# A change to a kernel

A Trainium2 kernel in raw Bass. Each change is traced through the code before it is run; then its result is given, and at the end why.

## The inputs

From the reference program:

~~~python
kernel_name = 'mk_xattn_ffn_d1_seqx_r4_8e1ab7'
~~~

The reference program's inputs, by name, type and shape:

~~~text
x: float32 [64, 256, 256]
ctx_1024: float32 [64, 120, 256]
L0_xattn_Wq: float32 [256, 256]
L0_xattn_bq: float32 [256]
L0_xattn_Wk: float32 [256, 256]
L0_xattn_bk: float32 [256]
L0_xattn_Wv: float32 [256, 256]
L0_xattn_bv: float32 [256]
L0_xattn_ln_gamma: float32 [256]
L0_xattn_ln_beta: float32 [256]
L0_ffn_gate_w: float32 [16, 256]
L0_ffn_expert_w: float32 [16, 256, 256]
L0_ffn_expert_b: float32 [16, 256]
~~~

## The kernel

This version passes the check below. Parts that the changes do not touch are left out, as marked.

~~~python
from contextlib import ExitStack
import concourse.bass as bass
from concourse import mybir
F32 = mybir.dt.float32
F32R = mybir.dt.float32r
BF16 = mybir.dt.bfloat16
I32 = mybir.dt.int32
U32 = mybir.dt.uint32
ALU = mybir.AluOpType
ACT = mybir.ActivationFunctionType
AX_X = mybir.AxisListType.X
P = 128
NB, S, D = 64, 256, 256
SC = 120
NH = 16
E = 16
NT = S // P
KC = D // P
# ... lines 19 to 33 stand in the diff
TILES = TOK // P + BINS
SPARE = (BINS + 1) * REGION
ROWS = SPARE + BINS * P
PAD_ID = TOK
OUT_ROWS = TOK + TILES * P
DUMP = TILES * P
BUMP = DUMP + 2 * E * P
LEAD, FILLS = 12, 34
V = 24
PAIRS = V // 2
FILL = TILES // FILLS
WHOLE_PAIRS = TOK // P // 2
TRIPS = (WHOLE_PAIRS + BINS) // PAIRS
MIXED = PAIRS - BINS
# ... lines 48 to 53 left out
QUAD = 32
# ... lines 55 to 62 left out
class Batch:
# ... lines 64 to 69 left out
    def exists(self):
        return 0 <= self.c < NB
    def times(self, k, plus=0):
        return k * self.c + plus
    def uses(self, bufs, k):
        return k * (self.c // bufs + 1)
    def buf(self, bufs):
        return self.c % bufs
def settle(eng, passed):
    eng.sem_inc(passed, 1)
def dense_steps(step, low, high):
    for s in range(low, high):
        step(Batch(s))
def expert_bodies(eng, body, k, peel_first=0, peel_last=0):
    for i in range(peel_first):
        body(k, i)
    with eng.Fori(peel_first, TRIPS - peel_last) as i:
        body(k, i)
    for i in range(TRIPS - peel_last, TRIPS):
        body(k, i)
def pair_number(k, i, j):
    return i * PAIRS + (k * TRIPS * PAIRS + j)
def mixed_pair(i, j):
    return isinstance(i, int) and i == TRIPS - 1 and MIXED <= j < PAIRS
def rows_loaded(k, i, j):
    n = j % PAIRS
    each_pass = 32 * TRIPS - 16 * (n >= MIXED)
# ... lines 97 to 104 stand in the diff
    return i * 32 + (32 * (j // PAIRS) + k * each_pass)
def first_trip(i):
    return isinstance(i, int) and i == 0
def table_reader(nc, eng, table, column, max_val):
    regs = [eng.alloc_register(f"column{column}_{n}") for n in range(V)]
    def read(k, i):
        count = min(P - i * V, V) if isinstance(i, int) else V
        row = column * 2 + k
        eng.load(regs[0:count], table[row:row + 1, bass.ds(i * V, count)])
        return [nc.snap(r, min_val=0, max_val=max_val[k]) for r in regs[0:count]]
# ... lines 115 to 121 stand in the diff
            return ctx.enter_context(nc.sbuf_tensor(name, shape, dt))
        def ps(name, shape, dt=F32):
            return ctx.enter_context(nc.psum_tensor(name, shape, dt))
        def sem(name):
            return ctx.enter_context(nc.semaphore(name))
# ... lines 127 to 130 left out
        before = sb("before", [P, P], BF16)
# ... lines 132 to 134 left out
        id_step = sb("id_step", [P, NT], I32)
# ... lines 136 to 138 left out
        expert_at = sb("expert_at", [1, E], I32)
# ... lines 140 to 157 left out
        pad_facts = sb("pad_facts", [P, 2, E, ROW - D])
        y = sb("y", [P, V, D])
# ... lines 160 to 171 left out
        rows = sb("rows", [P, 4, NT, ROW_PITCH])
        h2_t = sb("h2_t", [P, KC, NT, P])
        st = sb("st", [P, 3, 2, NT, 3])
        lnv = sb("lnv", [P, 3, NT])
# ... lines 176 to 185 stand in the diff
        cnt_i = sb("cnt_i", [P, 2, E], I32)
        cnt_f = sb("cnt_f", [P, 2, E])
        tiles_i = sb("tiles_i", [P, 2, E], I32)
        tiles_f = sb("tiles_f", [P, 2, E])
        over = sb("over", [P, 2, BINS])
        left_i = sb("left_i", [P, 2, BINS], I32)
# ... lines 192 to 197 left out
        table = sb("table", [4, P], I32)
# ... lines 199 to 203 left out
        mixed_at = sb("mixed_at", [P, 2, BINS], I32)
# ... lines 205 to 207 left out
        base_of = sb("base_of", [P, 4])
        there = sb("there", [P, 4])
        own_bump = sb("own_bump", [P, TILES])
        bump = sb("bump", [P, TILES])
        slack = sb("slack", [P, 1])
        last = sb("last", [P, BINS])
        row_in = sb("row_in", [P, V, FULL])
        row_flat = row_in[:].rearrange("p v r -> p (v r)")
# ... lines 216 to 222 stand in the diff
        wkv_head, wkv_rest = [b[:].rearrange("p b t c n -> p (b t c n)")[:, 0:KC * 2 * D]
                              .rearrange("p (c n) -> p c n", c=KC) for b in (row_head, row_rest)]
        new_rows = q_t[:, 0, 0, :]
# ... lines 226 to 233 left out
        logits = ps_mg[:, D:D + NT * E].rearrange("p (t e) -> p t e", e=E)
# ... lines 235 to 238 left out
        YB = len(ps_y)
# ... lines 240 to 297 left out
        s_h2t = sem("h2_t_copied")
        s_pg = sem("logits_ready")
        s_sc = sem("scores_copied")
# ... lines 301 to 313 stand in the diff
        s_prk = sem("ranks_ready")
        s_pick = sem("rank_picked")
        s_pos = sem("positions_ready")
# ... lines 317 to 324 left out
        s_in = [sem(f"row_pair_loaded{n}") for n in range(PAIRS)]
        s_in0 = sem("first_row_tile_loaded")
# ... lines 327 to 331 left out
        s_loc0 = sem("first_second_position_step")
# ... lines 333 to 335 left out
        s_mixed_loc = sem("mixed_second_position_step")
# ... lines 337 to 342 left out
        s_loc = sem("second_position_step")
        s_sum2 = sem("pair_rows_summed")
        s_put = [sem(f"pair_rows_put{n}") for n in range(PAIRS)]
# ... lines 346 to 354 left out
        def group(g):
# ... lines 356 to 358 left out
        def _(sp):
# ... lines 360 to 382 left out
            def prepare_experts(step):
                if step == SUM_STEP + 1:
                    sp.wait_ge(s_less, 2)
                    sp.dma_start(be_dram.rearrange("(p m) -> p m", p=P), be_less[:, 1]).then_inc(s_ebd, 16)
                for n in pieces(step - 4, 1):
# ... lines 388 to 390 left out
                if step in (LEAD - 4, LEAD - 3):
                    q = step - (LEAD - 4)
                    spare = bins[0][SPARE + 4 * q * P:SPARE + 4 * (q + 1) * P, :].rearrange("(j p) d -> p j d", p=P)
                    sp.dma_start(spare[:, :, 0:D], zeros[:, 0:D].unsqueeze(1).to_broadcast([P, 4, D])
                                 ).then_inc(s_init, 16)
                    sp.dma_start(spare[:, :, D:ROW], pad_facts[:, 1, 4 * q:4 * q + 4, :]).then_inc(s_init, 16)
                if step == 0:
                    sp.wait_ge(s_const, 2)
                    ends = bins[0][REGION:REGION + MIDDLES, :].rearrange("(r n) d -> n r d", n=REGION)[0:P]
                    sp.dma_start(ends[:, :, 0:D], zeros[:, 0:D].unsqueeze(1).to_broadcast([P, BINS, D])
                                 ).then_inc(s_init, 16)
                    sp.dma_start(ends[:, :, D:ROW], pad_facts[:, 0, BINS:2 * BINS, :]).then_inc(s_init, 16)
            def fill_second(n):
# ... lines 404 to 410 stand in the diff
                if nxt.exists():
                    load(nxt)
# ... lines 413 to 416 left out
            dense_steps(step, 0, NB)
# ... lines 418 to 429 left out
            def rows_of(k, i):
                firsts = first_rows(k, i)
                if isinstance(i, int) and i == TRIPS - 1:
                    firsts = firsts + [f for m in mixed_rows(k) for f in (m, None)]
                return firsts
            def load_first(k, i):
                def load_pair(firsts, j):
                    for t in range(1 if mixed_pair(i, j) else 2):
                        sp.dma_start(row_in[:, 2 * j + t, D:FULL], bins[k][bass.ds(firsts[2 * j + t], P), :]
                                     ).then_inc(s_in[j], 16)
                if first_trip(i):
                    sp.load(second_pair_regs, table[0:1, 2:4])
                    load_pair([None, None] + [nc.snap(r, min_val=0, max_val=ROWS - P) for r in second_pair_regs], 1)
                firsts = rows_of(k, i)
                for j in range(2 if first_trip(i) else 0, PAIRS):
                    if not first_trip(i):
                        sp.wait_ge(s_put[j], put_count(k, i, j))
                    load_pair(firsts, j)
            def load_second(k, i):
                firsts = rows_of(k, i)
                if first_trip(i):
                    for j in range(PAIRS):
                        sp.wait_ge(s_put[j], put_count(1, 0, j))
                for j in range(PAIRS):
                    if not first_trip(i):
# ... lines 455 to 461 stand in the diff
                sp.wait_ge(s_put[j], put_count(2, 0, j))
        @block.gpsimd
        def _(pool):
            steps = [0]
            def done(ins):
                steps[0] += 1
                ins.then_inc(s_step, 1)
                pool.wait_ge(s_step, steps[0])
            done(pool.memset(ident[:], 0.0))
            pool.affine_select(out=ident[:], in_=ident[:], compare_op=ALU.not_equal, fill=1.0, base=0,
                               pattern=[[-1, P]], channel_multiplier=1).then_inc(s_ident, 1)
# ... lines 473 to 475 left out
            done(pool.affine_select(out=before[:], in_=ones_bf[:], compare_op=ALU.is_gt, fill=0.0, base=0,
                                    pattern=[[1, P]], channel_multiplier=-1))
            done(pool.affine_select(out=not_before[:], in_=ones_bf[:], compare_op=ALU.is_ge, fill=0.0, base=0,
                                    pattern=[[-1, P]], channel_multiplier=1))
            def context_rest(b):
                pool.wait_ge(s_chead, b.times(1, 1))
                if b.c >= 2:
                    pool.wait_ge(s_pkv, (b - 2).times(1, 1))
                pool.tensor_tensor(c_rest[:, b.buf(2)], c_sb[:, b.buf(4)],
                                   c_head[:, b.buf(2)].bitcast(F32),
                                   ALU.subtract).then_inc(s_crest, 1)
            context_rest(Batch(0))
# ... lines 488 to 492 left out
            pool.affine_select(out=mask, in_=mask, compare_op=ALU.is_ge, fill=0.0, base=G - 1,
                               pattern=[[0, KC], [G, P // G], [0, G]], channel_multiplier=-1).then_inc(s_mask, 1)
# ... lines 495 to 499 left out
            base = bin_base[:].rearrange("p t c (r o) -> p t c r o", o=2)
            for t in range(NT):
                done(pool.iota(base[:, t, 0, :, 0], [[-REGION, BINS]], base=1 - REGION, channel_multiplier=0,
                               allow_small_or_imprecise_dtypes=True))
                done(pool.iota(base[:, t, 0, :, 1], [[REGION, BINS]], base=REGION, channel_multiplier=0,
                               allow_small_or_imprecise_dtypes=True))
            done(pool.memset(shift[:, 1, 0:1], 0.0))
            done(pool.iota(own_bump[:], [[P, TILES]], base=BUMP, channel_multiplier=1,
                           allow_small_or_imprecise_dtypes=True))
            done(pool.iota(expert_at[:], [[D, E]], base=0, channel_multiplier=0))
            done(pool.iota(shift[:, 1, 1:E + 1].rearrange("p (q o) -> p q o", o=2), [[P, BINS], [0, 2]], base=P,
                           channel_multiplier=0, allow_small_or_imprecise_dtypes=True))
            steps_of = floor_step[:].rearrange("p (r o) -> p r o", o=2)
            for o, sign in enumerate((1, -1)):
                done(pool.iota(steps_of[:, :, o], [[sign * REGION, BINS]], base=sign * REGION, channel_multiplier=0,
# ... lines 515 to 517 left out
            done(pool.iota(id_step[:], [[0, NT]], base=4 * S, channel_multiplier=0))
            done(pool.memset(rows[:, :, :, D:ROW_PITCH], 0.0))
# ... lines 520 to 523 left out
            ids = rows[:].bitcast(I32)[:, :, :, ID_COL]
            pool.iota(ids, [[S, 4], [1, NT]], base=0, channel_multiplier=NT).then_inc(s_const, 1)
            pool.wait_ge(s_beta, 16)
            def make_pads():
# ... lines 528 to 535 stand in the diff
                          channel_multiplier=1).then_inc(s_const, 1)
            def add_slab(n):
# ... lines 538 to 543 left out
            def add_bias(g):
# ... lines 545 to 549 left out
                pool.dma_start(we[:, :, group(g)],
                               be_dram[group(g)].partition_broadcast(P).unsqueeze(1).to_broadcast([P, KC, GROUP * D]),
                               accum_op=ALU.add).then_inc(s_fold[g % 2], 16)
            def subtract_heads(g):
                pool.wait_ge(s_wminus, GROUP * (g + 1))
                pool.dma_start(we[:, :, group(g)], we_minus, accum_op=ALU.add).then_inc(s_wrest, 16)
            def shift_of_x1(b):
                pool.wait_ge(s_rstd[2], b.times(1, 1))
                pool.tensor_tensor(rows[:, b.buf(4), :, S_COL], sigma[:], st[:, 2, b.buf(2), :, 1],
                                   ALU.subtract).then_inc(s_shift, 1)
            def step(s):
# ... lines 561 to 578 stand in the diff
                    if f.c >= 4:
# ... lines 580 to 590 stand in the diff
                    for t in range(NT):
                        pool.indirect_dma_start(
                            out=bins[0], in_=r[:, t, 0:ROW],
                            out_offset=bass.IndirectOffsetOnAxis(
                                ap=r[:, t, POS_COL:POS_COL + 1].bitcast(I32), axis=0),
# ... lines 596 to 602 left out
            dense_steps(step, 0, NB + 3)
            pool.wait_ge(s_prefill, 2 * 16 * FILLS)
            def put(k, i):
                for j in range(PAIRS):
                    first = first_trip(i) and j == 0
                    if not first:
                        pool.wait_ge(s_sum2, pair_number(k, i, j) + 1)
                        settle(pool, s_passed)
                    last = isinstance(i, int) and i == TRIPS - 1
                    for t in range(2 * j, 2 * j + (1 if last and j >= MIXED - 1 else 2)):
                        if first:
# ... lines 614 to 620 stand in the diff
            expert_bodies(pool, put, 1, peel_first=1, peel_last=1)
        @block.tensor
        def _(pe):
# ... lines 624 to 695 left out
            def gate_halves(b):
# ... lines 697 to 702 left out
                pe.wait_ge(s_q, (b + 2).times(2, 1) if (b + 2).exists() else 2 * NB)
                for t in range(NT):
                    for c in range(KC):
                        at = (t * KC + c) * QUAD
# ... lines 707 to 709 left out
            def gate(b):
                pe.wait_ge(s_lt, b.times(1, 1))
                pe.wait_ge(s_m, (b + 2).times(1, 1) if (b + 2).exists() else NB)
# ... lines 713 to 737 left out
            def step(s):
# ... lines 739 to 772 left out
            def transpose_tile(j, t, bank):
                for c in range(KC):
                    at = D + c * P
# ... lines 776 to 778 left out
            def transpose_rows(k, i, j):
                pe.wait_ge(s_in[j % PAIRS], rows_loaded(k, i, j))
# ... lines 781 to 787 left out
            def offsets(k, i):
                at = places(k, i)
                if isinstance(i, int) and i == TRIPS - 1:
                    pe.load(expert_regs, expert_at[:])
                    at = at + [nc.snap(r, min_val=0, max_val=(E - 1) * D) for r in expert_regs]
# ... lines 793 to 813 left out
            def first_pair(k, at, bank):
# ... lines 815 to 823 left out
                products_tile(0, 0, at, first_y[0]).then_inc(s_py0, 1)
# ... lines 825 to 827 left out
                products_tile(0, 1, at, first_y[1]).then_inc(s_py, 1)
            def multiply(k, i):
                at = first_at if first_trip(i) else offsets(k, i)
# ... lines 831 to 850 left out
        def _(act):
# ... lines 852 to 860 left out
            def inverse_root(n, b):
# ... lines 862 to 866 left out
                if n == 2:
                    if b.c >= 4:
                        act.wait_ge(s_row[b.buf(4)], (b - 4).uses(4, 32))
                    act.activation(sigma[:], lnv[:, n, :], ACT.Exp, scale=0.5)
                    of = rows[:, b.buf(4), :, RSTD_COL]
                act.activation(of, lnv[:, n, :], ACT.Exp, scale=-0.5).then_inc(s_rstd[n], 1)
            def copy_q(b, dc):
                act.wait_ge(s_pq, b.times(2, dc + 1))
                if dc == 0 and (b.c >= 1):
                    act.wait_ge(s_patt, (b - 1).times(1, 1))
                if b.c == 0:
# ... lines 878 to 883 stand in the diff
                    r = rows[:, b.buf(4), t, :]
                    a = act.activation(r[:, 0:D], x1[:, b.buf(2), t, :], ACT.Identity, bias=r[:, S_COL:S_COL + 1])
# ... lines 886 to 910 left out
            def step(s):
                p, b, f, nxt = s - 1, s - 2, s - 3, s + 1
                if f.exists():
                    copy_logit_halves(f)
                if s.exists():
# ... lines 916 to 918 left out
                if nxt.exists():
                    inverse_root(0, nxt)
                if b.exists():
                    inverse_root(2, b)
# ... lines 923 to 928 stand in the diff
                    copy_h2_t(b)
                if nxt.exists():
                    normalise_x(nxt)
                if s.exists():
                    copy_q(s, 1)
                if s.exists() and (s + 2).exists():
# ... lines 935 to 947 left out
            dense_steps(step, -1, NB + 3)
# ... lines 949 to 954 left out
            for t, landed in enumerate((s_in0, s_in[0])):
                at = nc.snap(first_regs[t], min_val=0, max_val=ROWS - P)
                act.dma_start(row_in[:, t, D:FULL], bins[0][bass.ds(at, P), :]).then_inc(landed, 16)
            def head_rows(k, i, j):
                number = pair_number(k, i, j)
                act.wait_ge(s_prt, number + 1)
                if not (isinstance(number, int) and number < RB):
# ... lines 962 to 974 stand in the diff
                if mixed_pair(i, j):
                    act.wait_ge(s_weights, k * BINS // 2 + (j - MIXED) // 2 + 1)
                    for o in range(2):
                        a = act.activation(bank[:, o, :], bank[:, o, :], ACT.Relu,
# ... lines 979 to 988 stand in the diff
            def first_pairs(k):
                number = pair_number(k, 0, 0)
                act.wait_ge(s_prt0, k + 1)
                if k == 1:
                    act.wait_ge(s_py, number + 1 - RB)
                act.activation(row_head[:, 0, 0], first_rt[0][:, 0], ACT.Copy).then_inc(s_rhead0, 1)
# ... lines 995 to 1003 stand in the diff
                    head_rows(k, 0, 1)
# ... lines 1005 to 1024 stand in the diff
                    weigh(k, TRIPS - 1, j)
        @block.vector
        def _(dve):
            dve.memset(eps[:], EPS).then_inc(s_zero, 1)
            dve.memset(idle[:].bitcast(U32), 0).then_inc(s_zero, 1)
            def moments(n, b, src):
                dve.bn_stats(st[:, n, b.buf(2)].rearrange("p t m -> p (t m)"),
                             src.rearrange("p t d -> p d t")).then_inc(s_mv[n], 1)
            def mean_shift(n, b):
# ... lines 1034 to 1064 stand in the diff
                                  onehot[:, b.buf(2)].rearrange("p t c e -> p (t c) e"),
                                  ALU.mult).then_inc(s_pick, 1)
            def place(b):
# ... lines 1068 to 1070 left out
                with nc.allow_low_precision(reason="one whole number of each sum is not zero"):
                    dve.tensor_reduce(rows[:, b.buf(4), :, POS_COL:RANK_COL + 1].bitcast(I32),
                                      picked[:].rearrange("p (t c) e -> p t c e", t=NT), AX_X, ALU.add,
# ... lines 1074 to 1084 left out
            def mask_ktv(b):
# ... lines 1086 to 1088 left out
                dve.tensor_tensor(kvm[:].rearrange("p c n -> p (c n)"), ktv,
                                  head_mask[:].rearrange("p c n -> p (c n)"), ALU.mult).then_inc(s_m, 1)
# ... lines 1091 to 1108 left out
            def centre_gate():
                dve.wait_ge(s_gsum, 1)
                dve.scalar_tensor_tensor(out=wg_centred[:, :, 0:E], in0=ps_fold[:, 0:E].unsqueeze(1).to_broadcast([P, KC, E]),
                                         scalar=1.0 / D, in1=wg[:], op0=ALU.mult, op1=ALU.add).then_inc(s_gfold, 1)
            def bias_less_sums():
                dve.wait_ge(s_slab, 16 * (SLABS - 1))
                dve.wait_ge(s_be_in, 16)
                dve.tensor_reduce(w_sums[:], slab_sum, AX_X, ALU.add).then_inc(s_wsum, 1)
                dve.wait_ge(s_wsum, 1)
                dve.tensor_tensor(be_less[:, 0], be_in[:], w_sums[:], ALU.subtract).then_inc(s_less, 1)
                dve.wait_ge(s_less, 1)
                dve.tensor_scalar(be_less[:, 1], be_less[:, 0], 1.0 / D, None, ALU.mult).then_inc(s_less, 1)
            def step(s):
                p, b, f, nxt = s - 1, s - 2, s - 3, s + 1
                if s.c == 0:
                    for c in range(KC):
# ... lines 1125 to 1127 left out
                        dve.tensor_tensor(wkv_rest[:, c, :], wkv[:, c, :], wkv_head[:, c, :].bitcast(F32),
                                          ALU.subtract).then_inc(s_wkvr, 1)
# ... lines 1130 to 1137 left out
                if nxt.exists():
                    dve.wait_ge(s_x[nxt.buf(4)], nxt.uses(4, 16))
                    moments(0, nxt, x_sb[:, nxt.buf(4)])
                if b.exists():
                    dve.wait_ge(s_x1, b.times(NT, NT))
                    moments(2, b, x1[:, b.buf(2)])
                if p.exists():
                    add_attention(p)
                if f.exists():
                    copy_scores(f)
                if p.exists():
                    dve.wait_ge(s_att, p.times(1, 1))
                    moments(1, p, att)
                if f.exists():
                    top_values(f)
                if nxt.exists():
# ... lines 1154 to 1159 stand in the diff
                        dve.wait_ge(s_bkv, 16)
                    add_kv_bias(s)
                if p.exists():
# ... lines 1163 to 1168 stand in the diff
                        dve.wait_ge(s_mask, 1)
                    mask_ktv(s)
                if p.exists():
                    finish_x1(p)
            dense_steps(step, -1, NB + 3)
            steps = [0]
            def done(*ins):
                steps[0] += 1
                ins[-1].then_inc(s_tab, 1)
                dve.wait_ge(s_tab, steps[0])
# ... lines 1179 to 1183 left out
            many, tp, first_runs, upto_pairs = [b.rearrange("p c (r o) -> p c r o", o=2)
# ... lines 1185 to 1187 left out
            done(dve.tensor_tensor(cnt_f[:], totals, base_less[:], ALU.subtract),
                 dve.tensor_tensor(cnt_i[:], totals, base_less[:], ALU.subtract))
# ... lines 1190 to 1192 left out
            done(dve.scalar_tensor_tensor(out=over[:], in0=tp[:, :, :, 0], scalar=-float(P), in1=many[:, :, :, 0],
                                          op0=ALU.mult, op1=ALU.add))
# ... lines 1195 to 1224 left out
            dve.tensor_scalar(found[:, 1], found[:, 1], float(E - 1), float(D), ALU.min,
                              ALU.mult).then_inc(s_found, 1)
# ... lines 1227 to 1230 left out
            done(dve.scalar_tensor_tensor(out=bases[:, :, 0], in0=before_pairs[:, 1, :, 0], scalar=float(P), in1=gone,
                                          op0=ALU.mult, op1=ALU.add))
            dve.tensor_scalar(new_rows, slack[:].to_broadcast([P, P]), float(P), float(P), ALU.add,
                              ALU.min).then_inc(s_new, 1)
            done(dve.scalar_tensor_tensor(out=bases[:, :, 1], in0=many[:, 1, :, 0], scalar=float(1 - P),
# ... lines 1236 to 1238 left out
            done(dve.tensor_scalar(cut[:], over[:], float(1 - P), None, ALU.add),
                 dve.scalar_tensor_tensor(out=last[:], in0=tp[:, 0, :, 1], scalar=-float(P), in1=many[:, 0, :, 1],
                                          op0=ALU.mult, op1=ALU.add))
            done(dve.tensor_scalar(last[:], last[:], float(1 - P), 0.0, ALU.add, ALU.max))
            done(dve.tensor_tensor(last[:], last[:], cut[:, 0], ALU.add))
            dve.scalar_tensor_tensor(out=mixed_at[:, 1], in0=upto_pairs[:, 1, :, 0], scalar=float(P), in1=gone,
                                     op0=ALU.mult, op1=ALU.add)
            dve.tensor_tensor(mixed_at[:, 0], middles, cut[:, 0], ALU.subtract).then_inc(s_mixed, 1)
            for o, side in enumerate((ALU.is_lt, ALU.is_ge)):
                i = dve.tensor_tensor(masks[:, :, o], tile_no[:].unsqueeze(2).to_broadcast([P, 2, BINS]), cut[:], side)
            done(i)
            dve.wait_ge(s_spread, 1)
            for these, limit in ((slice(0, P), ps_rank[:, 0:P]), (slice(P, TILES), last[:])):
                dve.scalar_tensor_tensor(out=bump[:, these], in0=limit, scalar=tile_no[:, 0:1], in1=own_bump[:, these],
                                         op0=ALU.is_le, op1=ALU.mult).then_inc(s_bump, 1)
            dve.wait_ge(s_bump, 2)
            def rest_rows(k, i, j):
                dve.wait_ge(s_rhead, pair_number(k, i, j) + 1)
# ... lines 1257 to 1302 stand in the diff
            def sum_tile(j, t, bank):
                slot = 2 * (j % PAIRS) + t
                return dve.scalar_tensor_tensor(out=row_in[:, slot, 0:D], in0=row_in[:, slot, D:2 * D],
                                                scalar=row_in[:, slot, D + S_COL:D + S_COL + 1],
                                                in1=bank[:, t, :], op0=ALU.subtract, op1=ALU.add)
            def place_pair(j):
                pair = slice(2 * j, 2 * j + 2)
                dve.tensor_copy(put_at[:, pair], row_in[:, pair, D + ID_COL].bitcast(I32))
            def sum_rows(k, i, j):
                number = pair_number(k, i, j)
                dve.wait_ge(s_y, number + 1)
                if mixed_pair(i, j):
                    bank, slot = ps_y[j % YB], 2 * j
                    if k == 0:
                        total = row_in[:, slot, 0:D]
                        half = sum_tile(j, 0, bank)
                    else:
                        dve.wait_ge(s_put[j], put_count(k, i, j))
                        dve.tensor_copy(put_at[:, slot:slot + 1], row_in[:, slot, D + ID_COL:D + ID_COL + 1].bitcast(I32))
                        total = y[:, slot]
                        half = dve.tensor_tensor(total, bank[:, 0, :], row_in[:, slot, 0:D], ALU.add)
                    half.then_inc(s_half, 1)
                    dve.wait_ge(s_half, k * BINS + j - MIXED + 1)
                    at = dve.tensor_tensor(total, bank[:, 1, :], total, ALU.add)
                elif k == 0:
                    sum_tile(j, 0, ps_y[j % YB])
                    at = sum_tile(j, 1, ps_y[j % YB])
                else:
                    if not (isinstance(number, int) and number < (TRIPS + 1) * PAIRS):
                        dve.wait_ge(s_put[j % PAIRS], put_count(k, i, j))
                    out_of = ps_y[j % YB]
                    j = j % PAIRS
                    pair = slice(2 * j, 2 * j + 2)
                    place_pair(j)
                    at = dve.tensor_tensor(y[:, pair], out_of[:], row_in[:, pair, 0:D], ALU.add)
                at.then_inc(s_sum2, 1)
            def first_pairs(k):
                number = pair_number(k, 0, 0)
                def sum_one(t):
                    if k == 0:
                        return sum_tile(0, t, first_y[t])
                    return dve.tensor_tensor(y[:, t], first_y[t][:, t, :], row_in[:, t, 0:D], ALU.add)
# ... lines 1345 to 1360 stand in the diff
                    place_pair(0)
                dve.wait_ge(s_y0, k + 1)
                sum_one(0).then_inc(s_sum0, 1)
                if k == 1:
                    rest_rows(k, 0, 1)
                dve.wait_ge(s_y, number + 1)
# ... lines 1367 to 1398 stand in the diff
                    sum_rows(k, TRIPS - 1, j)
def kernel(**inputs):
    import numpy as np
# ... lines 1402 to 1421 left out
    args = [nc.dram_tensor(f"in_{n}", a.shape, mybir.dt.from_np(a.dtype), kind="ExternalInput").ap()
            for n, a in arrays.items()]
    out = nc.dram_tensor("out_rows", (OUT_ROWS, D), F32, kind="ExternalOutput").ap()
# ... lines 1425 to 1427 left out
~~~

## The check

Each version is built for the chip and then run in the instruction-level simulator with its race detector on. The run must end, and the outputs must be finite and agree with the reference within bounds. A version can fail by a data race, a semaphore race, a deadlock, NaN or inf, wrong values, a read of memory that it has not written, or a refusal by the build. The simulator fills memory that was never written with NaN and refuses most reads of bytes that still belong to an earlier tile.

## Change 1, to the kernel above

~~~diff
--- before.py
+++ after.py
@@ -19,15 +19,12 @@
 TOK = NB * S
 SCALE = (D // NH) ** -0.5
 EPS = 1e-5
-W0_COL, W1_COL, S_COL, ID_COL, POS_COL, RANK_COL, E0_COL, E1_COL = range(D, D + 8)
-RSTD_COL = W0_COL
-FACTS = 8
-SCORE_COL = D + FACTS
-TOP_COL = SCORE_COL + E
-ROW = TOP_COL + 2
-ROW_PITCH = TOP_COL + 8
+S_COL, ID_COL, POS_COL, RANK_COL, RSTD_COL, SUM_COL, E0_COL, E1_COL, W1_COL = range(D, D + 9)
+W0_COL = RSTD_COL
+ROW = W1_COL + 1
+EXPS = 7 + E
+ROW_PITCH = W1_COL + EXPS
 FULL = D + ROW
-SUMMED = 2 * D + FACTS
 BINS = E // 2
 REGION = TOK + P
 MIDDLES = BINS * REGION
@@ -97,8 +94,6 @@
     return i * 32 + (32 * (j // PAIRS) + 32 - 16 * mixed_pair(i, j) + k * each_pass - 16 * (k + 1) * (n == 0))
 def weight_group(i, j):
     return i * (PAIRS // 2) + j // 2
-def tiles_of_group(i, j):
-    return slice(2 * j - 2, 2 * j + 1, 2) if mixed_pair(i, j) else slice(2 * j - 2, 2 * j + 2)
 def put_count(k, i, j):
     n = j % PAIRS
     each_pass = 32 * TRIPS - 16 * (n >= MIXED - 1)
@@ -115,7 +110,7 @@
     return read
 def build(nc, x, ctx_t, wkv_t, wq_t, gate_t, we_t, we_slabs, bkv, be, bq, gamma, beta, out):
     bins = [nc.dram_tensor("bins0", [ROWS, ROW], F32, kind="Internal").ap(),
-            nc.dram_tensor("bins1", [BUMP + TILES * P, SUMMED], F32, kind="Internal").ap()]
+            nc.dram_tensor("bins1", [BUMP + TILES * P, FULL], F32, kind="Internal").ap()]
     be_dram = nc.dram_tensor("be_dram", [E * D], F32, kind="Internal").ap()
     with ExitStack() as ctx:
         def sb(name, shape, dt=F32):
@@ -176,10 +171,9 @@
         rstd = sb("rstd", [P, 3, 2, NT])
         sigma = sb("sigma", [P, NT])
         nmr = sb("nmr", [P, NT])
-        top_i = sb("top_i", [P, 2, NT, 8], U32)
-        gaps = sb("gaps", [P, 4, E + 2])
-        exps = sb("exps", [P, 4, E + 2])
-        sums = sb("sums", [P, 4])
+        top_scores = sb("top_scores", [P, NT, 8 + E])
+        top, scores = top_scores[:, :, 0:8], top_scores[:, :, 8:8 + E]
+        gaps = sb("gaps", [P, NT, EXPS])
         inverse = sb("inverse", [P, 4])
         onehot = sb("onehot", [P, 2, NT, 2, E], BF16)
         picked = sb("picked", [P, NT * 2, E])
@@ -216,7 +210,7 @@
         wkv = row_flat[:, 0:4 * D].rearrange("p (c n) -> p c n", c=KC)
         slab_sum = row_flat[:, 4 * D:8 * D].rearrange("p (m j) -> p m j", m=ROW_CHUNKS)
         we_minus = row_flat[:, 8 * D:8 * D + KC * GROUP * D].rearrange("p (c n) -> p c n", c=KC)
-        tile_facts = row_flat[:, 12 * D:12 * D + TILES * FACTS].rearrange("p (n d) -> p n d", n=TILES)
+        tile_facts = row_flat[:, 12 * D:12 * D + TILES * (ROW - D)].rearrange("p (n d) -> p n d", n=TILES)
         put_at = sb("put_at", [P, V], I32)
         row_head = sb("row_head", [P, RB, 2, KC, P], F32R)
         row_rest = sb("row_rest", [P, RB, 2, KC, P], F32R)
@@ -301,13 +295,10 @@
         s_top = sem("top_values_ready")
         s_topi = sem("top_indices_ready")
         s_gap = sem("gap_ready")
-        s_e1 = sem("second_expert_in_row")
         s_pgt = sem("logit_halves_ready")
         s_lt = sem("logit_halves_copied")
         s_oh = sem("onehot_ready")
         s_exp = sem("exps_ready")
-        s_gap0 = sem("first_gaps_ready")
-        s_exp0 = sem("first_exps_ready")
         s_weight0 = sem("first_routing_weights_step")
         s_weight = sem("routing_weights_step")
         s_id = sem("ids_advanced")
@@ -404,7 +395,7 @@
                 rows1 = bins[1][n * FILL * P:(n + 1) * FILL * P, :].rearrange("(n p) d -> p n d", p=P)
                 sp.dma_start(rows1[:, :, 0:2 * D], zeros[:].unsqueeze(1).to_broadcast([P, FILL, 2 * D])
                              ).then_inc(s_prefill, 16)
-                sp.dma_start(rows1[:, :, 2 * D:SUMMED], tile_facts[:, n * FILL:(n + 1) * FILL, :]
+                sp.dma_start(rows1[:, :, 2 * D:FULL], tile_facts[:, n * FILL:(n + 1) * FILL, :]
                              ).then_inc(s_prefill, 16)
             def step(s):
                 nxt = s + 4
@@ -455,7 +446,7 @@
                         sp.wait_ge(s_sum2, pair_number(k, i, j) - PAIRS + 1)
                     for t in range(2 * j, 2 * j + (1 if mixed_pair(i, j) else 2)):
                         landed = s_in0 if first_trip(i) and t == 0 else s_in[j]
-                        sp.dma_start(row_in[:, t, 0:SUMMED], bins[k][bass.ds(firsts[t], P), :]).then_inc(landed, 16)
+                        sp.dma_start(row_in[:, t, 0:FULL], bins[k][bass.ds(firsts[t], P), :]).then_inc(landed, 16)
             expert_bodies(sp, load_first, 0, peel_first=1, peel_last=1)
             expert_bodies(sp, load_second, 1, peel_first=1, peel_last=1)
             for j in range(PAIRS):
@@ -528,8 +519,9 @@
                 pool.wait_ge(s_const, 1)
                 done(pool.memset(zeros[:], 0.0))
                 done(pool.memset(pad_facts[:], 0.0))
-                done(pool.memset(pad_facts[:, :, :, E1_COL - D], -1.0))
+                done(pool.memset(pad_facts[:, :, :, SUM_COL - D], 1.0))
                 number = pad_facts[:].bitcast(I32)
+                done(pool.iota(number[:, :, :, E1_COL - D], [[0, 2], [0, E]], base=E, channel_multiplier=0))
                 done(pool.iota(number[:, :, :, RANK_COL - D], [[E * P, 2], [P, E]], base=DUMP, channel_multiplier=1))
                 done(pool.memset(tile_facts, 0.0))
                 pool.iota(tile_facts.bitcast(I32)[:, :, ID_COL - D], [[P, TILES]], base=PAD_ID,
@@ -561,18 +553,19 @@
                 p = s - 1
                 if p.exists():
                     pool.wait_ge(s_x1, p.times(NT, NT))
-                if (s + 1).exists():
+                if s.c == 0:
                     context_rest(s + 1)
+                elif (s + 2).exists():
+                    context_rest(s + 2)
                 if s.exists():
                     n = s.buf(2)
                     pool.wait_ge(s_x[s.buf(4)], s.uses(4, 16))
                     pool.tensor_tensor(x_beta[:, n], x_sb[:, s.buf(4)],
                                        beta_sb[:].unsqueeze(1).to_broadcast([P, NT, D]),
                                        ALU.add).then_inc(s_xb, 1)
-                if p.exists():
-                    shift_of_x1(p)
                 if s.c == 0:
                     make_pads()
+                    context_rest(s + 2)
                 f = s - 3
                 if f.exists():
                     r = rows[:, f.buf(4)]
@@ -580,11 +573,11 @@
                         pool.wait_ge(s_row[f.buf(4)], (f - 4).uses(4, 32))
                         ids = r[:, :, ID_COL].bitcast(I32)
                         pool.tensor_tensor(ids, ids, id_step[:], ALU.add).then_inc(s_id, 1)
-                    pool.wait_ge(s_topi, f.times(1, 1))
-                    pool.tensor_copy(r[:, :, E1_COL], top_i[:, f.buf(2), :, 1]).then_inc(s_e1, 1)
+                if p.exists():
+                    shift_of_x1(p)
+                if f.exists():
                     if f.c >= 4:
                         pool.wait_ge(s_id, (f - 4).times(1, 1))
-                    pool.wait_ge(s_e1, f.times(1, 1))
                     pool.wait_ge(s_pos, f.times(1, 1))
                     if f.c == 0:
                         pool.wait_ge(s_init, 32)
@@ -614,7 +607,7 @@
                             pool.wait_ge(s_sum2 if t else s_sum0, pair_number(k, i, j) + 1 if t else k + 1)
                             settle(pool, s_passed)
                         pool.indirect_dma_start(
-                            out=bins[1] if k == 0 else out, in_=row_in[:, t, 0:SUMMED] if k == 0 else y[:, t, :],
+                            out=bins[1] if k == 0 else out, in_=row_in[:, t, :] if k == 0 else y[:, t, :],
                             out_offset=bass.IndirectOffsetOnAxis(ap=put_at[:, t:t + 1], axis=0),
                             in_offset=None).then_inc(s_put[j], 16)
             expert_bodies(pool, put, 0, peel_first=1, peel_last=1)
@@ -878,6 +871,9 @@
                     act.wait_ge(s_wq, 32)
                 act.activation(q_t[:, dc, :, :].rearrange("p t n -> p (t n)"), ps_q[dc][:, 0:S], ACT.Identity,
                                bias=bq_sb[:, dc:dc + 1]).then_inc(s_q, 1)
+            def gate_exps(b):
+                act.wait_ge(s_gap, b.times(1, 1))
+                act.activation(rows[:, b.buf(4), :, W1_COL:ROW_PITCH], gaps[:], ACT.Exp).then_inc(s_exp, 1)
             def shift_x1(b):
                 act.wait_ge(s_shift, b.times(1, 1))
                 for t in range(NT):
@@ -923,6 +919,8 @@
                     shift_x1(b)
                 if p.exists():
                     inverse_root(1, p)
+                if f.exists():
+                    gate_exps(f)
                 if s.exists():
                     copy_q(s, 0)
                 if b.exists():
@@ -962,13 +960,13 @@
                     act.wait_ge(s_py, number + 1 - RB)
                 tiles = slice(0, 1 if mixed_pair(i, j) else 2)
                 act.activation(row_head[:, j % RB, tiles], ps_rt[j % RB][:, tiles], ACT.Copy).then_inc(s_rhead, 1)
-            def gap_exps(tiles, gapped, count):
-                many = len(range(tiles.start, tiles.stop, tiles.step or 1))
-                act.wait_ge(gapped[0], count)
-                act.activation(exps[:, 0:many], gaps[:, 0:many], ACT.Exp).then_inc(gapped[1], 1)
             def weigh_tile(k, j, t, bank):
                 out_of, w = bank[:, t, :], D + (W0_COL, W1_COL)[k]
                 return act.activation(out_of, out_of, ACT.Relu, scale=row_in[:, 2 * (j % PAIRS) + t, w:w + 1])
+            def weights_made(i, j):
+                if first_trip(i) and j < 2:
+                    return s_weight0, 2 * (j + 1)
+                return s_weight, 2 * weight_group(i, j)
             def weigh(k, i, j):
                 act.wait_ge(s_py, pair_number(k, i, j) + 1)
                 bank = ps_y[j % YB]
@@ -979,10 +977,7 @@
                                            scale=mixed_weights[:, o, j - MIXED:j - MIXED + 1])
                 else:
                     if k == 0:
-                        if first_trip(i) and j == 1:
-                            act.wait_ge(s_weight0, 2 * 4)
-                        else:
-                            act.wait_ge(s_weight, 4 * weight_group(i, j))
+                        act.wait_ge(*weights_made(i, j))
                     weigh_tile(k, j, 0, bank)
                     a = weigh_tile(k, j, 1, bank)
                 a.then_inc(s_y, 1)
@@ -995,9 +990,8 @@
                 act.wait_ge(s_prt, number + 1)
                 act.activation(row_head[:, 0, 1], first_rt[1][:, 1], ACT.Copy).then_inc(s_rhead, 1)
                 if k == 0:
-                    gap_exps(slice(0, 2), (s_gap0, s_exp0), 1)
                     head_rows(k, 0, 1)
-                    act.wait_ge(s_weight0, 4)
+                    act.wait_ge(*weights_made(0, 0))
                 act.wait_ge(s_py0, k + 1)
                 weigh_tile(k, 0, 0, first_y[0]).then_inc(s_y0, 1)
                 if k == 1:
@@ -1005,20 +999,14 @@
                 act.wait_ge(s_py, number + 1)
                 weigh_tile(k, 0, 1, first_y[1]).then_inc(s_y, 1)
                 head_rows(k, 0, 2)
-                if k == 0:
-                    gap_exps(slice(2, 4), (s_gap0, s_exp0), 2)
                 weigh(k, 0, 1)
                 head_rows(k, 0, 3)
-                if k == 0:
-                    gap_exps(slice(4, 8), (s_gap, s_exp), 1)
             def choice(k, i):
                 if first_trip(i):
                     first_pairs(k)
                 for j in range(4 if first_trip(i) else 0, PAIRS):
                     head_rows(k, i, j)
                     weigh(k, i, j - 2)
-                    if k == 0 and j % 2 == 1:
-                        gap_exps(tiles_of_group(i, j), (s_gap, s_exp), weight_group(i, j))
             for k in range(2):
                 expert_bodies(act, choice, k, peel_first=2, peel_last=1)
                 for j in range(PAIRS - 2, PAIRS):
@@ -1034,31 +1022,33 @@
                 dve.wait_ge(s_rstd[n], b.times(1, 1))
                 dve.scalar_tensor_tensor(out=nmr[:], in0=st[:, n, b.buf(2), :, 1], scalar=-1.0,
                                          in1=rstd[:, n, b.buf(2), :], op0=ALU.mult, op1=ALU.mult).then_inc(s_nmr[n], 1)
-            def scores(b):
-                return rows[:, b.buf(4), :, SCORE_COL:TOP_COL]
-            def top(b):
-                return rows[:, b.buf(4), :, TOP_COL:ROW_PITCH]
             def copy_scores(b):
                 dve.wait_ge(s_pg, b.times(1, 1))
-                dve.tensor_tensor(scores(b), logits, rows[:, b.buf(4), :, RSTD_COL:RSTD_COL + 1].to_broadcast([P, NT, E]),
+                dve.tensor_tensor(scores, logits, rows[:, b.buf(4), :, RSTD_COL:RSTD_COL + 1].to_broadcast([P, NT, E]),
                                   ALU.mult).then_inc(s_sc, 1)
             def top_values(b):
                 dve.wait_ge(s_sc, b.times(1, 1))
                 for t in range(NT):
-                    i = dve.max(top(b)[:, t, :], scores(b)[:, t, :])
+                    i = dve.max(top[:, t, :], scores[:, t, :])
                 i.then_inc(s_top, 1)
             def top_indices(b):
                 dve.wait_ge(s_top, b.times(1, 1))
-                if b.c >= 2:
-                    dve.wait_ge(s_e1, (b - 2).times(1, 1))
                 for t in range(NT):
-                    i = dve.max_index(top_i[:, b.buf(2), t, :], top(b)[:, t, :], scores(b)[:, t, :])
+                    i = dve.max_index(rows[:, b.buf(4), t, E0_COL:E0_COL + 8].bitcast(U32), top[:, t, :], scores[:, t, :])
                 i.then_inc(s_topi, 1)
+            def score_gaps(b):
+                if b.c >= 1:
+                    dve.wait_ge(s_exp, (b - 1).times(1, 1))
+                dve.tensor_tensor(gaps[:], top_scores[:, :, 1:8 + E], top[:, :, 0:1].to_broadcast([P, NT, EXPS]),
+                                  ALU.subtract).then_inc(s_gap, 1)
             def mark_experts(b):
                 dve.wait_ge(s_topi, b.times(1, 1))
                 dve.tensor_tensor(onehot[:, b.buf(2)], iota_e[:].unsqueeze(1).unsqueeze(1).to_broadcast([P, NT, 2, E]),
-                                  top_i[:, b.buf(2), :, 0:2].unsqueeze(3).to_broadcast([P, NT, 2, E]),
+                                  rows[:, b.buf(4), :, E0_COL:E1_COL + 1].bitcast(U32).unsqueeze(3).to_broadcast([P, NT, 2, E]),
                                   ALU.is_equal).then_inc(s_oh, 1)
+            def sum_exps(b):
+                dve.wait_ge(s_exp, b.times(1, 1))
+                dve.tensor_reduce(rows[:, b.buf(4), :, SUM_COL], rows[:, b.buf(4), :, W1_COL + 7:ROW_PITCH], AX_X, ALU.add)
             def pick_ranks(b):
                 dve.wait_ge(s_prk, b.times(1, 1))
                 dve.tensor_tensor(picked[:], rank.rearrange("p t c e -> p (t c) e"),
@@ -1154,6 +1144,7 @@
                     mean_shift(0, nxt)
                 if f.exists():
                     top_indices(f)
+                    score_gaps(f)
                     mark_experts(f)
                 if s.exists():
                     if s.c == 0:
@@ -1163,6 +1154,7 @@
                     scale(p)
                 if f.exists():
                     pick_ranks(f)
+                    sum_exps(f)
                     place(f)
                 if s.exists():
                     if s.c == 0:
@@ -1257,46 +1249,37 @@
                 tiles = slice(0, 1 if mixed_pair(i, j) else 2)
                 dve.tensor_tensor(row_rest[:, j % RB, tiles], ps_rt[j % RB][:, tiles],
                                   row_head[:, j % RB, tiles].bitcast(F32), ALU.subtract).then_inc(s_rt, 1)
-            def locate(tiles, first, done, at):
+            def locate(tiles, first, done, at, made, group):
                 many = len(range(tiles.start, tiles.stop, tiles.step or 1))
                 facts = row_in[:, tiles, D:FULL]
                 here, worth = marks[:, 0, 0:many], marks[:, 1, 0:many]
+                w0, w1, total = [facts[:, :, c - D] for c in (W0_COL, W1_COL, SUM_COL)]
                 dve.tensor_tensor(here, iota_e[:].unsqueeze(1).to_broadcast([P, many, E]),
-                                  facts[:, :, E1_COL:E1_COL + 1].to_broadcast([P, many, E]), ALU.is_equal).then_inc(done, 1)
+                                  facts[:, :, E1_COL - D:E1_COL - D + 1].bitcast(U32).to_broadcast([P, many, E]),
+                                  ALU.is_equal).then_inc(done, 1)
+                dve.reciprocal(inverse[:, 0:many], total).then_inc(made, 1)
                 dve.wait_ge(done, at + 1)
                 dve.tensor_tensor(worth, here, base1[:].unsqueeze(1).to_broadcast([P, many, E]),
                                   ALU.mult).then_inc(done, 1)
+                dve.wait_ge(made, 2 * group - 1)
+                dve.tensor_tensor(w0, inverse[:, 0:many], w0, ALU.mult).then_inc(made, 1)
                 dve.wait_ge(done, at + 2)
                 dve.tensor_reduce(base_of[:, 0:many], worth, AX_X, ALU.add).then_inc(done, 1)
+                dve.wait_ge(made, 2 * group)
+                dve.tensor_tensor(w1, w0, w1, ALU.mult)
                 dve.wait_ge(done, at + 3)
-                dve.tensor_tensor(there[:, 0:many], base_of[:, 0:many], facts[:, :, RANK_COL].bitcast(I32),
+                dve.tensor_tensor(there[:, 0:many], base_of[:, 0:many], facts[:, :, RANK_COL - D].bitcast(I32),
                                   ALU.add).then_inc(done, 1)
                 dve.wait_ge(done, at + 4)
                 dve.tensor_tensor(put_at[:, tiles], there[:, 0:many], bump[:, bass.ds(first, many)], ALU.max)
-            def score_gaps(tiles, gapped):
-                many = len(range(tiles.start, tiles.stop, tiles.step or 1))
-                best = D + TOP_COL
-                dve.tensor_tensor(gaps[:, 0:many], row_in[:, tiles, D + SCORE_COL:FULL],
-                                  row_in[:, tiles, best:best + 1].to_broadcast([P, many, E + 2]),
-                                  ALU.subtract).then_inc(gapped[0], 1)
-            def routing_weights(tiles, gapped, count, made):
-                many = len(range(tiles.start, tiles.stop, tiles.step or 1))
-                first, second = [row_in[:, tiles, D + w] for w in (W0_COL, W1_COL)]
-                at = 4 * count - 4
-                dve.wait_ge(gapped[1], count)
-                dve.tensor_reduce(sums[:, 0:many], exps[:, 0:many, 0:E], AX_X, ALU.add).then_inc(made, 1)
-                dve.wait_ge(made, at + 1)
-                dve.reciprocal(inverse[:, 0:many], sums[:, 0:many]).then_inc(made, 1)
-                dve.wait_ge(made, at + 2)
-                dve.tensor_tensor(first, inverse[:, 0:many], row_in[:, tiles, D + RSTD_COL], ALU.mult).then_inc(made, 1)
-                dve.wait_ge(made, at + 3)
-                dve.tensor_tensor(second, first, exps[:, 0:many, E + 1], ALU.mult).then_inc(made, 1)
             def mixed_pairs(k, j):
                 bins = slice(j - 1 - MIXED, j + 1 - MIXED)
                 tiles = slice(2 * j - 2, 2 * j + 1, 2)
                 w = D + (W0_COL, W1_COL)[k]
                 if k == 0:
-                    dve.wait_ge(s_weight, 4 * weight_group(TRIPS - 1, j))
+                    group = weight_group(TRIPS - 1, j)
+                    locate(tiles, P + j - 1 - MIXED, s_mixed_loc, 4 * (j - 1 - MIXED) // 2, s_weight, group)
+                    dve.wait_ge(s_weight, 2 * group)
                 dve.tensor_tensor(mixed_weights[:, :, bins],
                                   row_in[:, tiles, w].unsqueeze(1).to_broadcast([P, 2, 2]),
                                   masks[:, k, :, bins], ALU.mult).then_inc(s_weights, 1)
@@ -1345,16 +1328,13 @@
                 if k == 0:
                     dve.wait_ge(s_in0, 16)
                     dve.wait_ge(s_in[0], rows_loaded(k, 0, 0))
-                    score_gaps(slice(0, 2), (s_gap0, s_exp0))
-                    locate(slice(0, 2), 0, s_loc0, 0)
+                    locate(slice(0, 2), 0, s_loc0, 0, s_weight0, 1)
                 for t, (headed, rested, count) in enumerate(((s_rhead0, s_rt0, k + 1), (s_rhead, s_rt, number + 1))):
                     dve.wait_ge(headed, count)
                     dve.tensor_tensor(row_rest[:, 0, t], first_rt[t][:, t], row_head[:, 0, t].bitcast(F32),
                                       ALU.subtract).then_inc(rested, 1)
                 if k == 0:
-                    routing_weights(slice(0, 2), (s_gap0, s_exp0), 1, s_weight0)
                     rest_rows(k, 0, 1)
-                    score_gaps(slice(2, 4), (s_gap0, s_exp0))
                 else:
                     dve.wait_ge(s_in0, 16 * (k + 1))
                     dve.wait_ge(s_in[0], rows_loaded(k, 0, 0))
@@ -1367,32 +1347,23 @@
                 sum_one(1).then_inc(s_sum2, 1)
                 rest_rows(k, 0, 2)
                 if k == 0:
-                    locate(slice(2, 4), 2, s_loc0, 4)
-                    routing_weights(slice(2, 4), (s_gap0, s_exp0), 2, s_weight0)
+                    locate(slice(2, 4), 2, s_loc0, 4, s_weight0, 2)
                 sum_rows(k, 0, 1)
                 rest_rows(k, 0, 3)
                 if k == 0:
-                    score_gaps(slice(4, 8), (s_gap, s_exp))
-                    locate(slice(4, 8), 4, s_loc, 0)
-                    routing_weights(slice(4, 8), (s_gap, s_exp), 1, s_weight)
+                    locate(slice(4, 8), 4, s_loc, 0, s_weight, 1)
             def choice(k, i):
                 if first_trip(i):
                     first_pairs(k)
                 for j in range(4 if first_trip(i) else 0, PAIRS):
                     rest_rows(k, i, j)
-                    grouped = k == 0 and j % 2 == 1
-                    tiles = tiles_of_group(i, j)
-                    if grouped:
-                        score_gaps(tiles, (s_gap, s_exp))
-                        if mixed_pair(i, j):
-                            locate(tiles, P + j - 1 - MIXED, s_mixed_loc, 4 * (j - 1 - MIXED) // 2)
-                        else:
-                            locate(tiles, i * V + (2 * j - 2), s_loc, i * (4 * PAIRS // 2) + (4 * (j // 2) - 4))
-                    sum_rows(k, i, j - 2)
-                    if grouped:
-                        routing_weights(tiles, (s_gap, s_exp), weight_group(i, j), s_weight)
                     if j % 2 == 1 and mixed_pair(i, j):
                         mixed_pairs(k, j)
+                    elif k == 0 and j % 2 == 1:
+                        locate(slice(2 * j - 2, 2 * j + 2), i * V + (2 * j - 2), s_loc,
+                               i * (4 * PAIRS // 2) + (4 * (j // 2) - 4),
+                               s_weight, weight_group(i, j))
+                    sum_rows(k, i, j - 2)
             for k in range(2):
                 expert_bodies(dve, choice, k, peel_first=1, peel_last=1)
                 for j in range(PAIRS - 2, PAIRS):
~~~

### Trace

1. The hunks in order:
 - Columns: S=256, ID=257, POS=258, RANK=259, RSTD=W0=260, SUM=261, E0=262, E1=263, W1=264; ROW=265, EXPS=23, ROW_PITCH=287, FULL=521.
 - `tiles_of_group` goes; `bins1` becomes FULL wide.
 - `top_i`, `exps` and `sums` go; `top_scores` and a `gaps` of [P,NT,23] come.
 - `tile_facts` takes nine columns; `s_e1`, `s_gap0` and `s_exp0` go.
 - SP fills and loads use FULL.
 - Pad facts get SUM=1 and integer E1=16.
 - Pool: `context_rest` runs one batch further ahead, `shift_of_x1` moves, the E1 copy goes, and `put` writes whole rows.
 - ACT: `gate_exps` is added, `gap_exps` goes, and weight waits count by 2.
 - DVE dense phase: scores, tops, gaps, indices and the sum of exps.
 - DVE expert phase: `locate` absorbs the weights, and `score_gaps`/`routing_weights` go.

2. Sizes. The old ROW was 282 and the old FULL 538, so `row_in` shrinks. `tile_facts` ends at 12*256 + 136*9 = 4296 elements, inside 24*521 = 12504. The two `dma_start` fills cover 0:512 and 512:521, which is all of FULL. No width is left unwritten.

3. Does `max_index` damage the facts? It writes E0_COL:E0_COL+8 = 262..269, over W1 at 264. `gate_exps` later writes 264..286 after `act.wait_ge(s_gap, ...)`. `score_gaps` follows `top_indices` on DVE, whose queue is strict FIFO in the Trainium skill's PSUM page, and its increment comes on completion. The exponentials therefore land second. `mark_experts` reads 262..263 only, disjoint from ACT's range. Both closed.

4. Exps contents. `top_scores[:, :, 1:24]` holds tops 1..7 and then 16 scores. Column W1 gets exp(second-best), and W1+7 = 271..286 gets the 16 score exps, which `sum_exps` reduces into 261. It waits for `s_exp`, and `place` comes after it before `s_pos`, which Pool awaits before its scatter. `gaps` has one buffer; `dve.wait_ge(s_exp, (b - 1).times(1, 1))` protects it. For b=0 there is no earlier reader.

5. Reuse of the four `rows` buffers. ACT waits for `s_row` of b-4 in `inverse_root(2, b)` before its own writes there. DVE reaches the same buffer after `s_pg`, whose PE chain is left out, but `copy_scores` also reads the RSTD that ACT wrote. The old version wrote the scores into that row at this same point, after the same `s_pg` wait. The hidden chain carries the ordering; no printed line contradicts it.

6. Pool's `context_rest`. Step 0 does batches 1 and 2 (batch 0 is done before), step 1 does 3, and step 61 does 63. Each batch appears once. Batch s+2 waits for `s_pkv` of batch s. Whether PE reaches that before needing Pool's later `shift_of_x1(p)` depends on left-out PE lines. The removed `s_e1` waits guarded only `top_i` and the E1 copy, both gone.

7. Weight counts. `made` rises by 2 per group: the reciprocal and the w0 product. For the first two pairs `s_weight0` is awaited at 2 and 4; for group 1 `s_weight` at 2. The w1 product carries no increment, but pass 0 on ACT reads only W0, and the put waits for `s_sum2` or `s_sum0`, later in the DVE FIFO. Counts agree.

8. Which columns does `locate` index? The kept line is `facts = row_in[:, tiles, D:FULL]`. SP and ACT load `row_in[:, t, D:FULL]` from a `bins[0]` row, so `facts` index 0 is payload column 0 and fact S_COL sits at index 256. The old code used `facts[:, :, E1_COL:E1_COL + 1]` and `facts[:, :, RANK_COL]`, agreeing with that. The new code uses `c - D`: W0 becomes 4, W1 becomes 8, SUM becomes 5, E1 becomes 7, RANK becomes 3. In `row_in` these are columns 260, 264, 261, 263 and 259, the x1 payload. True W0 lies at D + W0_COL = 516, which `weigh_tile` still reads through `w = D + (W0_COL, W1_COL)[k]`.

9. Consequence for accesses: `dve.tensor_tensor(w0, inverse[:, 0:many], w0, ALU.mult)` writes `row_in` column 260, and the w1 product writes 264. PE's `transpose_tile` starts at `at = D + c * P`, so for c=0 it covers 256..383 and includes both. Is the PE read ordered before the DVE write?
 - First pair, k=0: DVE waits for `s_in0` at 16 and `s_in[0]`, then calls `locate(slice(0, 2), 0, s_loc0, 0, s_weight0, 1)`. Its waits inside are only on `s_loc0` and `s_weight0`, raised by DVE itself. The waits for `s_rhead0` and `s_rhead`, which would prove that PE had transposed tiles 0 and 1, come afterwards.
 - PE waits for the loads before transposing, as `transpose_rows` shows with `s_in`; the first-tile lines are partly left out, yet ACT needs `s_prt0` and `s_prt` before `s_rhead0`/`s_rhead`. Nothing printed sets PE behind `s_weight0`, whose printed waiters are ACT's weighing and DVE itself.
 The payload of tiles 0 and 1 is thus written by DVE with no ordering against PE's reads.

10. Middle and last trips. Regular `locate` for j=5 follows `rest_rows(k, i, 5)`, which waits for `s_rhead` of pair 5, so both its pairs are already transposed. Tiles 2:4 follow `rest_rows(k, 0, 2)` and tiles 4:8 follow `rest_rows(k, 0, 3)`. In the last trip the mixed call also follows `rest_rows`. The collision is confined to the first pair.

11. What else the index does. `there` adds payload column 3 bitcast to I32: a positive float near 1 reads as about 1.06e9, and `ALU.max` with `bump` keeps it. The indirect put into `bins1` would then be far out of range. W0 at column 516 would stay the unnormalised RSTD, and padded payload zeros give an infinite reciprocal. All of these come later than, or depend on, the same first `locate`; the put waits for `s_sum0`, well after PE's transposes.

12. Forecast: the dense phase should run through. At the first expert pair, the misplaced W0/W1 writes hit bytes that PE transposes, with no semaphore between them, before the bad scatter index can be used. An unordered DVE write against a PE read is the first fault expected; the out-of-range put is the next candidate, with wrong values behind it.

Verdict before the run: it fails with a data race (chance of passing: 3 in 100).

### Result

The version failed with a data race.

~~~text
RaceCondition: Single-core race (core 0)
WRITE(row_in) without proper synchronization with prior op READ(row_in) which is PE instruction #2324, but this WRITE is only synchronized with PE instructions through #2305.
Prior Instruction I-7262 :  PE Matmult wait:S[first_row_tile_loaded]>=16 out=[dt.float32@ps_ht_set:[[512, 128], [1, 128]]] in=[dt.float32@ident_set:[[128, 128], [1, 128]], dt.float32@row_in_set+256:[[12504, 128], [1, 128]]] start_tensor_calc=True stop_tensor_calc=True is_transpose=True tile_size=(128, 128) tile_position=(0, 0) 
Current Instruction I-17338 : DVE TensorTensor wait:S[first_routing_weights_step]>=1 out=[dt.float32@row_in_set+260:[[12504, 128], [521, 2]]] in=[dt.float32@inverse_set:[[4, 128], [1, 2]], dt.float32@row_in_set+260:[[12504, 128], [521, 2]]] op=AluOpType.mult  update:S[first_routing_weights_step]++1
~~~

## Trying a fix

Steps 8 and 9 found it: DVE TensorTensor I-17338, waiting for `s_weight0` at 1, is the w0 product at `row_in` column 260, inside PE I-7262's transpose from 256. The `c - D` indices need a view starting at `2 * D`; moving that start corrects all five columns.

~~~diff
--- before.py
+++ after.py
@@ -1252,5 +1252,5 @@
             def locate(tiles, first, done, at, made, group):
                 many = len(range(tiles.start, tiles.stop, tiles.step or 1))
-                facts = row_in[:, tiles, D:FULL]
+                facts = row_in[:, tiles, 2 * D:FULL]
                 here, worth = marks[:, 0, 0:many], marks[:, 1, 0:many]
                 w0, w1, total = [facts[:, :, c - D] for c in (W0_COL, W1_COL, SUM_COL)]
~~~

The view now covers columns 512 to 520: RANK is 515, W0 516, SUM 517, E1 519 and W1 520. PE transposes only 256 to 511, so no write meets its reads, and the puts get true ranks. Pads divide by a sum of 1. The weight counts of two per group agree with ACT's waits. What remains is a fault in the expert phase that the early stop hid, or one resting on left-out lines; neither looks likely. Chance of passing: 88 in 100.

The patched version passed the check.

The run confirms the one-line address repair in the simulator; the patched version was not run on a chip. The patch cures the fault: both products and all five fact reads now use the stored facts, with no wait added and no part of the change given up. No other view in the printed lines needs the same shift. The weight counts and pad sums that the try relied on also held in the checked outputs, though neither was tested alone.

## Why change 1 failed

The deciding rule follows from the code's slices: an index into a view counts from the view's start, so the start and the index must together reach the column that the load filled. The message supplies the second rule: a write by one engine to bytes that another engine reads needs an order against that read, and waiting for the load that both use gives none.

Before the change, address separation protected these lines: the weights were written to fact columns outside the transposed payload, so they needed no wait for PE. For the first pair the old `routing_weights` call also came after the waits for `s_rhead0` and `s_rhead`; the change moved the products ahead of those waits, which is harmless only while the addresses stay apart.

A chip would be harmed: by the code, payload may change before PE reads it, W0 stays an unnormalised RSTD, and scatter positions come from payload bits (not run).

The trace in hindsight. Steps 8 and 9 decided it, and the message confirms the missing order for tile 0. Step 9's first-tile transposes were partly left out. Steps 5 and 6 rested on left-out PE lines; the patched version shows no fault there in the simulator. Steps 3 and 4 leaned on DVE order, where a later instruction's increment also stands for an earlier write. The stale reads measured on the Trainium skill's VectorE page are a different case, a later DVE instruction that reads an earlier one's output without a wait. Neither step was tested alone. Step 11's wrong positions and unnormalised weights were never reached in a run; the patched version lacks them, because all five indices now meet the facts.

To carry over. When a change re-indexes a view that is already sliced, add the slice's start to each new index and compare with the column the producer fills. Then check whether a misplaced write meets bytes that another engine reads with no order between the two.
